# A change to a kernel

A Trainium2 kernel in raw Bass. Each change is traced through the code before it is run; then its result is given, and at the end why.

## The inputs

From the reference program:

~~~python
kernel_name = 'mk_adaln_d1_jaxref_r8_b6ec93'
~~~

The reference program's inputs, by name, type and shape:

~~~text
L0_attn_x: float32 [1, 2048, 128]
L0_attn_Wq: float32 [128, 1024]
L0_attn_bq: float32 [1024]
L0_attn_Wk: float32 [128, 256]
L0_attn_bk: float32 [256]
L0_attn_Wv: float32 [128, 256]
L0_attn_bv: float32 [256]
L0_attn_Wo: float32 [1024, 128]
L0_attn_bo: float32 [128]
L0_ffn_gate: float32 [128, 8]
L0_ffn_experts_w1: float32 [8, 128, 512]
L0_ffn_experts_w2: float32 [8, 512, 128]
L0_ffn_experts_w3: float32 [8, 128, 512]
L0_c: float32 [1, 128]
L0_wmod: float32 [128, 768]
~~~

## The kernel

This version passes the check below. Parts that the changes do not touch are left out, as marked.

~~~python
from contextlib import ExitStack
import numpy as np
import concourse.bass as bass
from concourse import mybir
ALU = mybir.AluOpType
ACT = mybir.ActivationFunctionType
AX = mybir.AxisListType
F32 = mybir.dt.float32
F32R = mybir.dt.float32r
BF16 = mybir.dt.bfloat16
P = 128
BANK = 512
HEAD = 64
HALF = HEAD // 2
LN_EPS = 1e-5
GATE_FLOOR = 0.25
MASKED = -1e30
ROPE_BASE = 10000.0
def rotary_tables(tokens):
    inv_freq = (1.0 / np.float32(ROPE_BASE) ** (np.arange(0, HEAD, 2, dtype=np.float32) / np.float32(HEAD)))
    angle = np.arange(tokens, dtype=np.float32)[:, None] * inv_freq.astype(np.float32)[None, :]
    cos, sin = np.cos(angle).astype(np.float32), np.sin(angle).astype(np.float32)
    return cos, np.concatenate([-sin, sin], 1)
def constants(tokens, experts):
    cos, sin = rotary_tables(tokens)
    row, col = np.arange(P)[:, None], np.arange(P)[None, :]
    earlier = np.arange(experts)[None, :] < np.arange(experts)[:, None]
    return {
        "k_cos": cos,
        "k_sin": sin,
        "k_ident": np.eye(P, dtype=np.float32),
        "k_causal": np.stack([np.where(col <= row, 0.0, MASKED), np.where(row <= col, 0.0, MASKED)], 1)
        .astype(np.float32),
        "k_earlier": np.broadcast_to(earlier.astype(np.float32).reshape(1, -1), (P, experts * experts)).copy(),
    }
def block_kernel(nc, x_in, Wq, bq, Wk, bk, Wv, bv, Wo, bo, gate, w1, w2, w3, c, wmod,
                 cos, sin, ident_in, causal_in, earlier_in, out):
    T, E = x_in.shape[1], x_in.shape[2]
    GROUPS = Wk.shape[1] // HEAD
    QH = Wq.shape[1] // HEAD // GROUPS
    PAIRS = QH // 2
    TILES = T // P
    QK = (QH + 1) * HEAD
    QKV = QK + HEAD
    NX, INNER = w1.shape[0], w1.shape[2]
    IT = INNER // P
    TB = BANK // P
    CHUNKS = TILES // TB
    SCALE = float(HEAD) ** -0.5
    assert E == P and SCALE == 0.125 and QH == 4
    PAIR_STEPS = range(CHUNKS * PAIRS)
    N_J = CHUNKS * PAIRS
    def spread(*lists):
        keyed = [(lo + (hi - lo) * (k + 0.5) / len(items), n, k, item)
                 for n, (items, lo, hi) in enumerate(lists) for k, item in enumerate(items)]
        return [item for *_, item in sorted(keyed, key=lambda x: x[:3])]
    def max_steps(J):
        ch = J % N_J // PAIRS
        steps = []
        for m in range(2):
            steps += [("max", J, m, t, b) for t in range(TB) for b in range(ch + 1)]
            steps.append(("qmax", J, m))
        return steps
    def prep_steps(ch):
        i = ch * TB
        return [("proj", i), ("proj", i + 1), ("low", i), ("proj", i + 2), ("low", i + 1), ("qk", i),
                ("proj", i + 3), ("low", i + 2), ("qk", i + 1), ("low", i + 3), ("qk", i + 2), ("qk", i + 3)]
    def tail_steps(J):
        steps = [("sum", J, m, piece) for m in range(2) for piece in range(4)]
        steps += [("sumT", J), ("inv", J), ("norm", J)]
        return steps + ([("out", J // PAIRS)] if J % PAIRS == PAIRS - 1 else [])
    next_maxima = [("qk", i) for i in range(TILES, TILES + TB)] + max_steps(N_J)
    i = TILES
    next_parts = [("proj", i), ("proj", i + 1), ("low", i), ("proj", i + 2), ("low", i + 1), ("proj", i + 3),
                  ("low", i + 2), ("low", i + 3)]
    lead_in = next_parts + next_maxima
    body = [("values",)]
    pending = []
    for J in PAIR_STEPS:
        ch = J // PAIRS
# ... lines 81 to 98 left out
    class Counts:
        def __init__(self, order):
            self.order = order
            self.at = {}
            number = {}
            for x in order:
                self.at[x] = number.setdefault(x[0], 0)
                number[x[0]] += 1
            self.number = number
            self.slot_at, self.engine_of = {}, []
            for x in order:
                for key, engine in {
                    "proj": [(x, "dve")], "qk": [(("q",) + x[1:], "act"), (("k",) + x[1:], "act")],
                    "max": [(x, "dve")], "qmax": [(x, "act")], "sumT": [(x, "dve")], "inv": [(x, "act")],
                    "out": [(x, "dve")],
                }.get(x[0], []):
                    self.slot_at[key] = len(self.engine_of)
                    self.engine_of.append(engine)
            self.vector_links = sum(1 for x in order if (x[0] == "qmax" and x[1] % N_J >= PAIRS)
                                    or (x[0] == "sum" and (x[1] >= PAIRS or x[3] in (0, 3))))
        def emptied(self, key):
            n = self.slot_at[key]
            return self.engine_of[n], self.engine_of[:n + 1].count(self.engine_of[n])
    QUADS = 7
    quad_of, quad_owner = {}, []
    for x in body:
        if x[0] == "s" and x[3] == 0:
            _, J, q, _, m = x
            if q < J // PAIRS or q == 0:
                quad_of[J, m, q] = len(quad_owner)
                quad_owner.append((J, m, q))
    with ExitStack() as ctx:
        def sb(name, shape, dt=F32):
            return ctx.enter_context(nc.sbuf_tensor(name, shape, dt))
        def sem(name):
            return ctx.enter_context(nc.semaphore(name))
        PS = ctx.enter_context(nc.psum_tensor("PS", [P, 8, BANK], F32))
        SCORES, RING, AV = 0, 4, 6
        ident = sb("ident", [P, P])
        ident16 = sb("ident16", [P, P], BF16)
        causal16 = sb("causal16", [P, 2, P], BF16)
        cos_sb = sb("cos_sb", [P, TILES, HALF])
        sin_sb = sb("sin_sb", [P, TILES, HEAD])
        wqkv = sb("wqkv", [P, GROUPS + 1, QKV])
        bqkv = sb("bqkv", [P, GROUPS + 1, QKV])
        wo_sb = sb("wo_sb", [P, GROUPS, PAIRS, E])
        c_sb = sb("c_sb", [P, 1])
        ones = sb("ones", [P, 1])
        gate_sb = sb("gate_sb", [P, NX])
        modcol = sb("modcol", [P, 4])
        gates = sb("gates", [P, 2, E])
        XA = sb("XA", [P, TILES, E])
        hT = sb("hT", [P, TILES, P])
        stats = sb("stats", [P, TILES, 6])
        moments = sb("moments", [P, TILES, 2])
        rstd = sb("rstd", [P, TILES])
        qkv_sb = sb("qkv_sb", [P, 2, QK])
# ... lines 156 to 158 left out
        q_split = sb("q_split", [P, TB, QH, 2, HEAD], F32R)
        k_split = sb("k_split", [P, TB, 2, P], F32R)
        q_max = sb("q_max", [P, 2, TB, QH, P], F32R)
        QT = sb("QT", [P, 2, QH, BANK], F32R)
        QMT = sb("QMT", [P, QH, BANK], F32R)
        KT = sb("KT", [P, 2, T], F32R)
        V = sb("V", [P, TILES, HEAD])
        V_next = sb("V_next", [P, TB, HEAD])
        part_max = sb("part_max", [P, TB, CHUNKS])
        inv_sum = sb("inv_sum", [P, TB * 2])
        inv_wide = sb("inv_wide", [P, TB, 2, HEAD])
        inv_sumT = sb("inv_sumT", [P, BANK])
        attnT = sb("attnT", [P, PAIRS, BANK])
        full = sb("full", [P, QUADS, TB, BANK])
        diag = sb("diag", [P, 2, TB, BANK])
        X = full[:, 0].rearrange("p a b -> p (a b)").rearrange("p (i e) -> p i e", e=E)
        wmod_sb = full[:, 1].rearrange("p a b -> p (a b)")[:, 0:6 * E]
        causal = full[:, 2, 0, 0:2 * P].rearrange("p (a b) -> p a b", b=P)
        silu_c, bo_sb, gate_bo = (full[:, 2, 1, n * P:(n + 1) * P] for n in range(3))
        gate_abs, gate_sign = (full[:, 2, 2, n * 2 * E:(n + 1) * 2 * E].rearrange("p (a b) -> p a b", b=E)
                               for n in range(2))
        hidden = full[:, 1:3]
        weights = full[:, 3:5].rearrange("p n a b -> p n (a b)")
        w1_sb, w3_sb = weights[:, :, 0:INNER], weights[:, :, INNER:2 * INNER]
# ... lines 183 to 198 left out
        dve_chain, silu_c_ready, mod_filled, mod_ready = (
            sem("dve_chain"), sem("silu_c_ready"), sem("mod_filled"), sem("mod_ready"))
        var_ready, std_ready, norm_ready = sem("var_ready"), sem("std_ready"), sem("norm_ready")
        norm_transposed, hT_ready = sem("norm_transposed"), sem("hT_ready")
        q_scaled = sem("q_scaled")
        proj_added, pool_chain, rotated_ready, pool_added = (
            sem("proj_added"), sem("pool_chain"), sem("rotated_ready"), sem("pool_added"))
        ring_filled, ring_act, ring_dve, vector_chain = (
            sem("ring_filled"), sem("ring_act"), sem("ring_dve"), sem("vector_chain"))
        max_ready, scores_ready, probs_ready, pv_done = (
            sem("max_ready"), sem("scores_ready"), sem("probs_ready"), sem("pv_done"))
        sum_ready, inv_ready, attn_ready = sem("sum_ready"), sem("inv_ready"), sem("attn_ready")
        engine_through, group_go, pads_ready, values_ready = (
            sem("engine_through"), sem("group_go"), sem("pads_ready"), sem("values_ready"))
        parts_ready, low_ready, q_max_ready = sem("parts_ready"), sem("low_ready"), sem("q_max_ready")
        router_filled, logits_ready, exp_logits, tok_w_ready = (
            sem("router_filled"), sem("logits_ready"), sem("exp_logits"), sem("tok_w_ready"))
        ld_w = [sem("ld_w0"), sem("ld_w1")]
        w2_ready = sem("w2_ready")
        gu_filled, silu_ready, hidden_ready = sem("gu_filled"), sem("silu_ready"), sem("hidden_ready")
        y_filled, y_added = sem("y_filled"), sem("y_added")
        stored = sem("stored")
        block = ctx.enter_context(nc.Block())
        POOL_OPS = 4
        def loop_sems(n):
            k = n.number
            return [
                (proj_added, k.get("proj", 0)), (pool_chain, POOL_OPS * k.get("proj", 0)),
                (rotated_ready, k.get("proj", 0)), (pool_added, k.get("poolsum", 0)),
                (ring_filled, len(n.engine_of)), (ring_act, n.engine_of.count("act")),
                (ring_dve, n.engine_of.count("dve")), (vector_chain, n.vector_links),
                (max_ready, k.get("qmax", 0)), (scores_ready, k.get("s", 0)), (probs_ready, k.get("s", 0)),
                (pv_done, k.get("pv", 0)), (sum_ready, k.get("sum", 0) // 4), (inv_ready, k.get("sumT", 0)),
                (attn_ready, k.get("norm", 0)), (values_ready, k.get("values", 0)),
                (parts_ready, k.get("low", 0)), (low_ready, k.get("low", 0)), (q_max_ready, k.get("low", 0)),
            ]
        ring_sem = {"act": ring_act, "dve": ring_dve}
        def ring_bank(n, width):
            return PS[:, RING + n % 2, 0:width]
        lead, loop = Counts(lead_in), Counts(body)
        UNITS = CHUNKS * IT
        @block.sync
        def _(sp):
            sp.dma_start(X[:], x_in[0].rearrange("(i p) e -> p i e", p=P)).then_inc(ld_x, 16)
            sp.dma_start(wmod_sb[:], wmod).then_inc(ld_mod, 16)
            sp.dma_start(c_sb[:], c.rearrange("a e -> e a")).then_inc(ld_mod, 16)
            sp.dma_start(ident[:], ident_in).then_inc(ld_const, 16)
            sp.dma_start(causal[:], causal_in).then_inc(ld_const, 16)
            sp.dma_start(bo_sb[:], bo.partition_broadcast(P)).then_inc(ld_const, 16)
# ... lines 248 to 257 left out
            def load_expert(e, b):
                sp.dma_start(w1_sb[:, b, :], w1[bass.ds(e, 1)].rearrange("o h i -> h (o i)")).then_inc(ld_w[b], 16)
                sp.dma_start(w3_sb[:, b, :], w3[bass.ds(e, 1)].rearrange("o h i -> h (o i)")).then_inc(ld_w[b], 16)
                sp.dma_start(w2_sb[:, b, :, :], w2[bass.ds(e, 1)].rearrange("o (t p) h -> p (o t) h", p=P))\
                  .then_inc(ld_w[b], 16)
            def end_walk(n):
                for s, count in loop_sems(n):
                    if count:
                        sp.wait_ge(s, count)
                sp.wait_ge(engine_through, 4)
                for s, count in loop_sems(n):
                    if count:
                        sp.sem_clear(s)
                sp.sem_clear(engine_through)
                sp.sem_inc(group_go, 1)
            end_walk(lead)
            with sp.Fori(0, GROUPS) as g:
                end_walk(loop)
            sp.dma_start(full[:, 5, 2, 0:NX * NX], earlier_in).then_inc(ld_router, 16)
            for b in range(2):
                load_expert(b, b)
# ... lines 279 to 287 left out
        def _(pool):
            chain = [0]
            def link(ins):
                chain[0] += 1
                ins.then_inc(pool_chain, 1)
                return chain[0]
            def gate_w2(b):
                nc.gpsimd.tensor_tensor(w2_gated[:, b], w2_sb[:, b],
                                        gates[:, 1:2, :].broadcast_to([P, IT, E]), ALU.mult).then_inc(w2_ready, 1)
            nc.gpsimd.memset(ones[:], 1.0)
            nc.gpsimd.memset(k_split[:, :, 1, HEAD:HEAD + 1].bitcast(F32), 1.0)
            nc.gpsimd.memset(k_split[:, :, 1, HEAD + 1:P].bitcast(F32), 0.0)
            nc.gpsimd.memset(q_max[:, :, :, :, HEAD + 1:P].bitcast(F32), 0.0)
            for r in range(1, TB):
                last = nc.gpsimd.memset(diag[:, :, r, 0:r * P], 0.0)
            last.then_inc(pads_ready, 1)
            pool.wait_ge(ld_attn, 240)
            def walk(n, ends):
                chain[0] = 0
                for x in n.order:
                    if x[0] == "proj":
                        rotary(n, x)
                    elif x[0] == "poolsum":
                        _, J, m, q = x
                        pool.wait_ge(pv_done, n.at["pv", J, q, 1] + 1)
                        if q > 1:
                            pool.wait_ge(pool_added, n.at["poolsum", J, m, q - 1] + 1)
                        a, b = quad_of[J, m, q] % QUADS, quad_of[J, m, q - 1] % QUADS
                        nc.gpsimd.tensor_tensor(full[:, a], full[:, a], full[:, b], ALU.add).then_inc(pool_added, 1)
                pool.sem_inc(engine_through, 1)
                pool.wait_ge(group_go, ends)
            def rotary(n, x):
                i = x[1] % TILES
                pool.wait_ge(proj_added, n.at[x] + 1)
                if n.at[x] >= 2:
                    pool.wait_ge(low_ready, n.at[x] - 1)
                    pool.wait_ge(q_max_ready, n.at[x] - 1)
                qk = qkv_sb[:, i % 2, :].rearrange("p (h n) -> p h n", n=HEAD)
                rc = rot_cos[:].rearrange("p (h n) -> p h n", n=HEAD)
                rs = rot_sin[:].rearrange("p (h n) -> p h n", n=HEAD)
                ro = rotated[:, i % 2].rearrange("p (h n) -> p h n", n=HEAD)
                halves = 2 * (QH + 1)
                link(nc.gpsimd.tensor_tensor(rot_cos[:].rearrange("p (h n) -> p h n", n=HALF),
                                             qkv_sb[:, i % 2, :].rearrange("p (h n) -> p h n", n=HALF),
                                             cos_sb[:, i:i + 1, :].broadcast_to([P, halves, HALF]), ALU.mult))
                for lo, hi in ((0, HALF), (HALF, HEAD)):
                    sn = sin_sb[:, i:i + 1, lo:hi].broadcast_to([P, QH + 1, HALF])
                    done = link(nc.gpsimd.tensor_tensor(rs[:, :, lo:hi], qk[:, :, HALF - lo:HEAD - lo], sn, ALU.mult))
                pool.wait_ge(pool_chain, done)
                done = link(nc.gpsimd.tensor_tensor(ro, rc, rs, ALU.add))
                assert chain[0] == POOL_OPS * (n.at[x] + 1)
                pool.wait_ge(pool_chain, done)
                pool.sem_inc(rotated_ready, 1)
            walk(lead, 1)
            with pool.Fori(0, GROUPS) as g:
                walk(loop, g + 2)
            def gate_w2(b):
                nc.gpsimd.tensor_tensor(w2_gated[:, b], w2_sb[:, b],
                                        gates[:, 1:2, :].broadcast_to([P, IT, E]), ALU.mult).then_inc(w2_ready, 1)
            pool.wait_ge(mod_ready, 1)
            for b in range(2):
                pool.wait_ge(ld_w[b], 48)
                gate_w2(b)
            with pool.Fori(0, NX // 2 - 1) as turn:
                e0 = turn * 2
                for b in range(2):
                    pool.wait_ge(ld_w[b], e0 * 24 + 96)
                    pool.wait_ge(y_filled, (e0 + b + 1) * CHUNKS)
                    gate_w2(b)
        @block.scalar
        def _(act):
            act.wait_ge(ld_mod, 32)
            nc.scalar.activation(silu_c[:], c_sb[:, 0:1].broadcast_to([P, P]), ACT.Silu).then_inc(silu_c_ready, 1)
            def norm(k):
                act.wait_ge(var_ready, k + 1)
                nc.scalar.activation(rstd[:], moments[:, :, 1], ACT.Sqrt).then_inc(std_ready, 1)
                if k == 0:
                    act.wait_ge(mod_ready, 1)
                for r in range(CHUNKS):
                    act.wait_ge(norm_transposed, k * CHUNKS + r + 1)
                    nc.scalar.activation(hT[:, r * TB:(r + 1) * TB, :].rearrange("p a b -> p (a b)"), PS[:, r, :],
                                         ACT.Identity, bias=modcol[:, 2 * k:2 * k + 1],
                                         scale=modcol[:, 2 * k + 1:2 * k + 2]).then_inc(hT_ready, 1)
            norm(0)
            def ring_to(n, dst, key, width, shape=None):
                slot = n.slot_at[key]
                act.wait_ge(ring_filled, slot + 1)
                src = PS[:, RING + slot % 2, 0:width]
                if shape:
                    src = src.rearrange("p (a b) -> p a b", a=shape)
                nc.scalar.activation(dst, src, ACT.Copy).then_inc(ring_act, 1)
            def exps(n, x):
                _, J, q, z, m = x
                ch = J // PAIRS
                b = SCORES + 2 * (n.at[x] % 2)
                if q < ch:
                    k = quad_of[J, m, q]
                    if z == 0 and k >= QUADS:
                        oJ, om, oq = quad_owner[k - QUADS]
                        if oq >= oJ // PAIRS - 1:
                            act.wait_ge(ring_filled, n.slot_at["sumT", oJ] + 1)
                        else:
                            act.wait_ge(pool_added, n.at["poolsum", oJ, om, oq + 1] + 1)
                    act.wait_ge(scores_ready, n.at[x] + 1)
                    nc.scalar.activation(full[:, k % QUADS, 2 * z:2 * z + 2, :].rearrange("p a b -> p (a b)"),
                                         PS[:, b:b + 2, :].rearrange("p a b -> p (a b)"), ACT.Exp)\
                      .then_inc(probs_ready, 1)
                else:
                    if z == 0 and J > 0:
                        act.wait_ge(pv_done, n.at["pv", J - 1, (J - 1) // PAIRS, 1] + 1)
                        act.wait_ge(sum_ready, 2 * (J - 1) + m + 1)
                    act.wait_ge(scores_ready, n.at[x] + 1)
                    for r in (2 * z, 2 * z + 1):
                        last = nc.scalar.activation(diag[:, m, r, r * P:BANK], PS[:, b + r % 2, r * P:BANK], ACT.Exp)
                    last.then_inc(probs_ready, 1)
            def round_parts(n, x):
                b, ch = x[1] % TB, x[1] // TB
                act.wait_ge(rotated_ready, n.at[x] + 1)
                if ("k", x[1] - TB) in n.slot_at:
                    act.wait_ge(ring_filled, n.slot_at["k", x[1] - TB] + 1)
                q = rotated[:, b % 2, 0:QH * HEAD].rearrange("p (h n) -> p h n", n=HEAD)
                k = rotated[:, b % 2, QH * HEAD:QK].unsqueeze(1).broadcast_to([P, 2, HEAD])
                nc.scalar.copy(q_split[:, b, :, 0, :], q)
                nc.scalar.copy(k_split[:, b, 0, :].rearrange("p (a n) -> p a n", a=2), k).then_inc(parts_ready, 1)
                nc.scalar.copy(q_max[:, ch % 2, b, :, 0:HEAD], q).then_inc(q_max_ready, 1)
            def walk(n, ends):
                for x in n.order:
                    if x[0] == "low":
                        round_parts(n, x)
                    elif x[0] == "qk":
                        i = x[1] % TILES
                        ch, t = divmod(i, TB)
                        ring_to(n, QT[:, ch % 2, :, t * P:(t + 1) * P], ("q",) + x[1:], QH * P, QH)
                        ring_to(n, KT[:, :, i * P:(i + 1) * P], ("k",) + x[1:], 2 * P, 2)
                    elif x[0] == "qmax":
                        ring_to(n, QMT[:, 2 * (x[1] % PAIRS) + x[2], :], x, BANK)
                    elif x[0] == "s":
                        exps(n, x)
                    elif x[0] == "values":
                        nc.scalar.copy(V[:, 0:TB, :], V_next[:]).then_inc(values_ready, 1)
                    elif x[0] == "inv":
                        if x[1] > 0:
                            act.wait_ge(attn_ready, x[1])
                        ring_to(n, inv_sumT[:], x, BANK)
                act.sem_inc(engine_through, 1)
                act.wait_ge(group_go, ends)
            act.wait_ge(pads_ready, 1)
            walk(lead, 1)
            with act.Fori(0, GROUPS) as g:
                walk(loop, g + 2)
            norm(1)
            act.wait_ge(logits_ready, 1)
            nc.scalar.activation(tok_w[:], logits[:], ACT.Exp).then_inc(exp_logits, 1)
            with act.Fori(0, NX // 2) as turn:
                e0 = turn * 2
                for u in range(2 * UNITS):
                    act.wait_ge(gu_filled, e0 * UNITS + u + 1)
                    nc.scalar.activation(silu_g[:, u % 2, :], PS[:, 2 * (u % 2), :], ACT.Silu).then_inc(silu_ready, 1)
        @block.vector
        def _(dve):
            chain = [0]
            def link(ins):
                chain[0] += 1
                ins.then_inc(dve_chain, 1)
                dve.wait_ge(dve_chain, chain[0])
            def norm(k, source):
                for i in range(TILES):
                    last = nc.vector.bn_stats(stats[:, i, :], source[:, i, :])
# ... lines 456 to 496 left out
            vlinks = [0]
            def vlink(ins):
                vlinks[0] += 1
                ins.then_inc(vector_chain, 1)
                dve.wait_ge(vector_chain, vlinks[0])
            def step(n, x, g):
                def ring_wait(key):
                    dve.wait_ge(ring_filled, n.slot_at[key] + 1)
                    return RING + n.slot_at[key] % 2
                kind = x[0]
                if kind == "proj":
                    i = x[1]
                    bank = ring_wait(x)
                    if n.at[x] >= 2:
                        dve.wait_ge(rotated_ready, n.at[x] - 1)
# ... lines 512 to 515 left out
                    nc.vector.tensor_tensor(v, PS[:, bank, QK:QKV],
                                            bqkv[:, bass.ds(g, 1), QK:QKV].rearrange("p o n -> p (o n)"), ALU.add)\
                      .then_inc(ring_dve, 1)
                elif kind == "low":
                    b = x[1] % TB
# ... lines 521 to 526 left out
                elif kind == "max":
                    _, J, m, t, b = x
                    ch = J % N_J // PAIRS
                    bank = ring_wait(x)
                    width = BANK if b < ch else (t + 1) * P
                    if ch == 0:
                        nc.vector.tensor_reduce(q_max[:, 0, t, 2 * (J % PAIRS) + m, HEAD:HEAD + 1],
                                                PS[:, bank, 0:width], AX.X, ALU.max, negate=True).then_inc(ring_dve, 1)
                    else:
                        nc.vector.reduce_max(part_max[:, t, b:b + 1], PS[:, bank, 0:width], AX.X).then_inc(ring_dve, 1)
                elif kind == "qmax":
                    _, J, m = x
                    ch = J % N_J // PAIRS
                    dve.wait_ge(ring_dve, n.emptied(("max", J, m, TB - 1, ch))[1])
                    if ch:
                        vlink(nc.vector.tensor_reduce(q_max[:, ch % 2, :, 2 * (J % PAIRS) + m, HEAD],
                                                      part_max[:, :, 0:ch + 1], AX.X, ALU.max, negate=True))
                    dve.sem_inc(max_ready, 1)
                elif kind == "sum":
                    _, J, m, piece = x
                    ch = J // PAIRS
                    acc = full[:, quad_of[J, m, max(ch - 1, 0)] % QUADS]
                    if piece == 0:
                        dve.wait_ge(probs_ready, n.at["s", J, ch, 1, m] + 1)
                        if ch:
                            dve.wait_ge(pv_done, n.at["pv", J, ch - 1, 1] + 1)
                        elif quad_of[J, m, 0] >= QUADS:
                            raise AssertionError("the ring of quads starts with chunk 0")
                        if ch > 1:
                            dve.wait_ge(pool_added, n.at["poolsum", J, m, ch - 1] + 1)
                    if piece < 2:
                        k = slice(2 * piece, 2 * piece + 2)
                        if ch:
                            vlink(nc.vector.tensor_tensor(acc[:, k], acc[:, k], diag[:, m, k], ALU.add))
                        elif piece == 0:
                            vlink(nc.vector.tensor_tensor(acc[:, 0:2], diag[:, m, 0:2], diag[:, m, 2:4], ALU.add))
                    elif piece == 2:
                        if ch:
                            vlink(nc.vector.tensor_tensor(acc[:, 0:2], acc[:, 0:2], acc[:, 2:4], ALU.add))
                    else:
                        vlink(nc.vector.tensor_tensor(acc[:, 0], acc[:, 0], acc[:, 1], ALU.add))
                        dve.sem_inc(sum_ready, 1)
                elif kind == "sumT":
                    bank = ring_wait(x)
                    nc.vector.reciprocal(inv_sum[:], PS[:, bank, 0:2 * TB]).then_inc(ring_dve, 1)
                    dve.wait_ge(ring_dve, n.emptied(x)[1])
                    nc.vector.tensor_copy(inv_wide[:].rearrange("p t m n -> p (t m) n"),
                                          inv_sum[:].unsqueeze(2).broadcast_to([P, TB * 2, HEAD])).then_inc(inv_ready, 1)
                elif kind == "norm":
                    J = x[1]
                    dve.wait_ge(ring_act, n.emptied(("inv", J))[1])
                    dve.wait_ge(pv_done, n.at["pv", J, J // PAIRS, 1] + 1)
                    nc.vector.tensor_tensor(attnT[:, J % PAIRS, :], PS[:, AV + J % 2, :], inv_sumT[:], ALU.mult)\
                      .then_inc(attn_ready, 1)
                elif kind == "out":
                    bank = ring_wait(x)
                    ch = x[1]
                    rows = XA[:, ch * TB:(ch + 1) * TB, :].rearrange("p a b -> p (a b)")
                    nc.vector.tensor_tensor(rows, rows, PS[:, bank, :], ALU.add).then_inc(ring_dve, 1)
            dve.wait_ge(pads_ready, 1)
            def walk(n, g, ends):
                vlinks[0] = 0
                for x in n.order:
                    step(n, x, g + 1 if x[0] == "proj" and x[1] >= TILES else g)
                dve.sem_inc(engine_through, 1)
                dve.wait_ge(group_go, ends)
# ... lines 593 to 623 left out
            def gate_up(e0, u):
                dve.wait_ge(silu_ready, e0 * UNITS + u + 1)
                ch, it = divmod(u, IT)
                nc.vector.tensor_tensor(hidden[:, ch % 2, it, :], silu_g[:, u % 2, :], PS[:, 2 * (u % 2) + 1, :],
                                        ALU.mult).then_inc(hidden_ready, 1)
            def add_expert(e0, ch):
                dve.wait_ge(y_filled, e0 * CHUNKS + ch + 1)
                e = e0 + ch // CHUNKS
                for t in range(TB):
                    i = ch % CHUNKS * TB + t
                    nc.vector.scalar_tensor_tensor(
                        out=XA[:, i, :], in0=PS[:, 4 + ch % 2, t * P:(t + 1) * P],
                        scalar=tok_wT[:, bass.ds(e, 1), i:i + 1].rearrange("p o t -> p (o t)"), in1=XA[:, i, :],
                        op0=ALU.mult, op1=ALU.add).then_inc(y_added, 1)
            with dve.Fori(0, NX // 2) as turn:
                e0 = turn * 2
# ... lines 640 to 646 left out
        def _(pe):
# ... lines 648 to 655 left out
            last.then_inc(mod_filled, 1)
            def norm(k):
                if k == 0:
                    pe.wait_ge(ld_const, 64)
                for r in range(CHUNKS):
                    pe.wait_ge(norm_ready, k * CHUNKS + r + 1)
                    for t in range(TB):
                        last = nc.tensor.transpose(PS[:, r, t * P:(t + 1) * P], X[:, r * TB + t, :], ident[:])
                    last.then_inc(norm_transposed, 1)
# ... lines 665 to 667 left out
            known = {}
            def need(s, value):
                if known.get(id(s), 0) < value:
                    known[id(s)] = value
                    pe.wait_ge(s, value)
            def step(n, x, g):
                def ring_bank(key):
                    k = n.slot_at[key]
                    if k >= 2:
                        engine = n.engine_of[k - 2]
                        need(ring_sem[engine], n.engine_of[:k - 1].count(engine))
                    return RING + k % 2
                def taken(key):
                    if key in n.slot_at:
                        engine, count = n.emptied(key)
                        need(ring_sem[engine], count)
                kind = x[0]
                if kind == "proj":
                    nc.tensor.matmul(PS[:, ring_bank(x), 0:QKV], hT[:, x[1] % TILES, :],
                                     wqkv[:, bass.ds(g, 1), :].rearrange("p o n -> p (o n)"),
                                     start=True, stop=True).then_inc(ring_filled, 1)
                elif kind == "qk":
                    i = x[1]
                    need(low_ready, n.at["low", i] + 1)
                    bank = ring_bank(("q", i))
                    for h in range(QH):
                        last = nc.tensor.transpose(PS[:, bank, h * P:(h + 1) * P],
                                                   q_split[:, i % TB, h].rearrange("p a b -> p (a b)").bitcast(F32),
                                                   ident[:])
                    last.then_inc(ring_filled, 1)
                    bank = ring_bank(("k", i))
                    for m in range(2):
                        last = nc.tensor.transpose(PS[:, bank, m * P:(m + 1) * P], k_split[:, i % TB, m].bitcast(F32),
                                                   ident[:])
                    last.then_inc(ring_filled, 1)
                elif kind == "max":
                    _, J, m, t, b = x
# ... lines 705 to 711 left out
                    if last_bank:
                        last = nc.tensor.matmul(PS[:, bank, w - P:w], ident16[:], causal16[:, 0, :],
                                                start=False, stop=True)
                    last.then_inc(ring_filled, 1)
                elif kind == "qmax":
                    _, J, m = x
# ... lines 718 to 721 left out
                    for t in range(TB):
                        last = nc.tensor.transpose(PS[:, bank, t * P:(t + 1) * P],
                                                   q_max[:, J // PAIRS % 2, t, 2 * (J % PAIRS) + m, :].bitcast(F32),
                                                   ident[:])
                    last.then_inc(ring_filled, 1)
                elif kind == "s":
                    _, J, q, z, m = x
# ... lines 729 to 745 left out
                elif kind == "pv":
# ... lines 747 to 750 left out
                    if q == 0 and z == 0 and J >= 2:
                        need(attn_ready, J - 1)
                    for r in (2 * z, 2 * z + 1):
                        kt = q * TB + r
                        q0 = r * P if q == ch else 0
                        for m in range(2):
                            pT = full[:, quad_of[J, m, q] % QUADS, r, :] if q < ch else diag[:, m, r, q0:BANK]
                            last = nc.tensor.matmul(PS[HEAD * m:HEAD * (m + 1), AV + J % 2, q0:BANK], V[:, kt, :],
                                                    pT, start=(kt == 0), stop=(kt == ch * TB + TB - 1))
                    last.then_inc(pv_done, 1)
                elif kind == "sumT":
                    J = x[1]
                    need(sum_ready, 2 * J + 2)
                    bank = ring_bank(x)
                    for t in range(TB):
                        for m in range(2):
                            acc = full[:, quad_of[J, m, max(J // PAIRS - 1, 0)] % QUADS, 0, t * P:(t + 1) * P]
                            last = nc.tensor.matmul(PS[:, bank, 2 * t + m:2 * t + m + 1], acc, ones[:],
                                                    start=True, stop=True)
                    last.then_inc(ring_filled, 1)
                elif kind == "inv":
                    J = x[1]
                    need(inv_ready, J + 1)
                    bank = ring_bank(x)
                    for t in range(TB):
                        last = nc.tensor.transpose(PS[:, bank, t * P:(t + 1) * P],
                                                   inv_wide[:, t].rearrange("p a b -> p (a b)"), ident[:])
                    last.then_inc(ring_filled, 1)
                elif kind == "out":
                    ch = x[1]
                    need(attn_ready, PAIRS * (ch + 1))
                    bank = ring_bank(x)
                    for t in range(TB):
                        for j in range(PAIRS):
                            last = nc.tensor.matmul(PS[:, bank, t * P:(t + 1) * P], attnT[:, j, t * P:(t + 1) * P],
                                                    wo_sb[:, bass.ds(g, 1), j, :].rearrange("p o n -> p (o n)"),
                                                    start=(j == 0), stop=(j == PAIRS - 1))
                    last.then_inc(ring_filled, 1)
            pe.wait_ge(pads_ready, 1)
            pe.wait_ge(q_scaled, 1)
            def walk(n, g, ends):
                known.clear()
                for x in n.order:
                    step(n, x, g + 1 if x[0] == "proj" and x[1] >= TILES else g)
                pe.sem_inc(engine_through, 1)
                pe.wait_ge(group_go, ends)
# ... lines 797 to 805 left out
            def gate_up(e0, u):
                b, it, ch = u // UNITS, u % IT, u % UNITS // IT
                if u % UNITS == 0:
                    pe.wait_ge(ld_w[b], e0 * 24 + 48)
                if u >= 2:
                    pe.wait_ge(hidden_ready, e0 * UNITS + u - 1)
                for m, w in enumerate((w1_sb, w3_sb)):
                    last = nc.tensor.matmul(PS[:, 2 * (u % 2) + m, :], w[:, b, it * P:(it + 1) * P],
                                            hT[:, ch * TB:(ch + 1) * TB, :].rearrange("p a b -> p (a b)"),
                                            start=True, stop=True)
                last.then_inc(gu_filled, 1)
# ... lines 817 to 837 left out
_INS = ["L0_attn_x", "L0_attn_Wq", "L0_attn_bq", "L0_attn_Wk", "L0_attn_bk", "L0_attn_Wv", "L0_attn_bv",
        "L0_attn_Wo", "L0_attn_bo", "L0_ffn_gate", "L0_ffn_experts_w1", "L0_ffn_experts_w2",
        "L0_ffn_experts_w3", "L0_c", "L0_wmod"]
_OUTS = [((1, 2048, 128), "float32")]
def kernel(**inputs):
# ... lines 843 to 850 left out
    for name, a in laid.items():
        arrays[f"in_{name}_dram"] = a
        args.append(nc.dram_tensor(f"in_{name}_dram", a.shape, _mybir.dt.from_np(a.dtype), kind="ExternalInput").ap())
    for i, (shape, dtype) in enumerate(_OUTS):
        dt = _mybir.dt.from_np(_np.dtype(dtype))
        args.append(nc.dram_tensor(f"out_{i}_dram", shape, dt, kind="ExternalOutput").ap())
# ... lines 857 to 860 left out
~~~

## The check

Each version is built for the chip and then run in the instruction-level simulator with its race detector on. The run must end, and the outputs must be finite and agree with the reference within bounds. A version can fail by a data race, a semaphore race, a deadlock, NaN or inf, wrong values, a read of memory that it has not written, or a refusal by the build. The simulator fills memory that was never written with NaN and refuses most reads of bytes that still belong to an earlier tile.

## Change 1, to the kernel above

~~~diff
--- before.py
+++ after.py
@@ -66,8 +66,9 @@
         return [("proj", i), ("proj", i + 1), ("low", i), ("proj", i + 2), ("low", i + 1), ("qk", i),
                 ("proj", i + 3), ("low", i + 2), ("qk", i + 1), ("low", i + 3), ("qk", i + 2), ("qk", i + 3)]
     def tail_steps(J):
-        steps = [("sum", J, m, piece) for m in range(2) for piece in range(4)]
-        steps += [("sumT", J), ("inv", J), ("norm", J)]
+        steps = [("poolsum", J, m, J // PAIRS) for m in range(2)]
+        steps += [("sum", J, m, piece) for m in range(2) for piece in range(3)]
+        steps += [("rowsum", J), ("inverse", J), ("norm", J)]
         return steps + ([("out", J // PAIRS)] if J % PAIRS == PAIRS - 1 else [])
     next_maxima = [("qk", i) for i in range(TILES, TILES + TB)] + max_steps(N_J)
     i = TILES
@@ -109,13 +110,14 @@
             for x in order:
                 for key, engine in {
                     "proj": [(x, "dve")], "qk": [(("q",) + x[1:], "act"), (("k",) + x[1:], "act")],
-                    "max": [(x, "dve")], "qmax": [(x, "act")], "sumT": [(x, "dve")], "inv": [(x, "act")],
+                    "max": [(x, "dve")], "qmax": [(x, "act")], "rowsum": [(x, "dve")],
                     "out": [(x, "dve")],
                 }.get(x[0], []):
                     self.slot_at[key] = len(self.engine_of)
                     self.engine_of.append(engine)
-            self.vector_links = sum(1 for x in order if (x[0] == "qmax" and x[1] % N_J >= PAIRS)
-                                    or (x[0] == "sum" and (x[1] >= PAIRS or x[3] in (0, 3))))
+            self.vector_links = sum((x[0] == "qmax" and x[1] % N_J >= PAIRS)
+                                    + (x[0] == "sum" and x[1] >= PAIRS and x[3] == 1) + 2 * (x[0] == "inverse")
+                                    for x in order)
         def emptied(self, key):
             n = self.slot_at[key]
             return self.engine_of[n], self.engine_of[:n + 1].count(self.engine_of[n])
@@ -143,7 +145,7 @@
         bqkv = sb("bqkv", [P, GROUPS + 1, QKV])
         wo_sb = sb("wo_sb", [P, GROUPS, PAIRS, E])
         c_sb = sb("c_sb", [P, 1])
-        ones = sb("ones", [P, 1])
+        ones = sb("ones", [P, HEAD])
         gate_sb = sb("gate_sb", [P, NX])
         modcol = sb("modcol", [P, 4])
         gates = sb("gates", [P, 2, E])
@@ -165,9 +167,9 @@
         V = sb("V", [P, TILES, HEAD])
         V_next = sb("V_next", [P, TB, HEAD])
         part_max = sb("part_max", [P, TB, CHUNKS])
-        inv_sum = sb("inv_sum", [P, TB * 2])
-        inv_wide = sb("inv_wide", [P, TB, 2, HEAD])
-        inv_sumT = sb("inv_sumT", [P, BANK])
+        sum_cols = sb("sum_cols", [P, BANK])
+        inv_cols = sb("inv_cols", [P, BANK // 32])
+        inv_rows = sb("inv_rows", [P, BANK])
         attnT = sb("attnT", [P, PAIRS, BANK])
         full = sb("full", [P, QUADS, TB, BANK])
         diag = sb("diag", [P, 2, TB, BANK])
@@ -207,7 +209,7 @@
             sem("ring_filled"), sem("ring_act"), sem("ring_dve"), sem("vector_chain"))
         max_ready, scores_ready, probs_ready, pv_done = (
             sem("max_ready"), sem("scores_ready"), sem("probs_ready"), sem("pv_done"))
-        sum_ready, inv_ready, attn_ready = sem("sum_ready"), sem("inv_ready"), sem("attn_ready")
+        sum_ready, attn_ready = sem("sum_ready"), sem("attn_ready")
         engine_through, group_go, pads_ready, values_ready = (
             sem("engine_through"), sem("group_go"), sem("pads_ready"), sem("values_ready"))
         parts_ready, low_ready, q_max_ready = sem("parts_ready"), sem("low_ready"), sem("q_max_ready")
@@ -228,7 +230,7 @@
                 (ring_filled, len(n.engine_of)), (ring_act, n.engine_of.count("act")),
                 (ring_dve, n.engine_of.count("dve")), (vector_chain, n.vector_links),
                 (max_ready, k.get("qmax", 0)), (scores_ready, k.get("s", 0)), (probs_ready, k.get("s", 0)),
-                (pv_done, k.get("pv", 0)), (sum_ready, k.get("sum", 0) // 4), (inv_ready, k.get("sumT", 0)),
+                (pv_done, k.get("pv", 0)), (sum_ready, k.get("sum", 0) // 3),
                 (attn_ready, k.get("norm", 0)), (values_ready, k.get("values", 0)),
                 (parts_ready, k.get("low", 0)), (low_ready, k.get("low", 0)), (q_max_ready, k.get("low", 0)),
             ]
@@ -309,11 +311,27 @@
                         rotary(n, x)
                     elif x[0] == "poolsum":
                         _, J, m, q = x
-                        pool.wait_ge(pv_done, n.at["pv", J, q, 1] + 1)
+                        ch = J // PAIRS
                         if q > 1:
                             pool.wait_ge(pool_added, n.at["poolsum", J, m, q - 1] + 1)
-                        a, b = quad_of[J, m, q] % QUADS, quad_of[J, m, q - 1] % QUADS
-                        nc.gpsimd.tensor_tensor(full[:, a], full[:, a], full[:, b], ALU.add).then_inc(pool_added, 1)
+                        if q < ch:
+                            pool.wait_ge(pv_done, n.at["pv", J, q, 1] + 1)
+                            a, b = quad_of[J, m, q] % QUADS, quad_of[J, m, q - 1] % QUADS
+                            nc.gpsimd.tensor_tensor(full[:, a], full[:, a], full[:, b], ALU.add)\
+                              .then_inc(pool_added, 1)
+                            continue
+                        pool.wait_ge(probs_ready, n.at["s", J, ch, 1, m] + 1)
+                        acc = full[:, quad_of[J, m, max(ch - 1, 0)] % QUADS]
+                        if ch:
+                            pool.wait_ge(pv_done, n.at["pv", J, ch - 1, 1] + 1)
+                            for r in range(TB):
+                                last = nc.gpsimd.tensor_tensor(acc[:, r, r * P:BANK], acc[:, r, r * P:BANK],
+                                                               diag[:, m, r, r * P:BANK], ALU.add)
+                        else:
+                            for r in range(0, TB, 2):
+                                last = nc.gpsimd.tensor_tensor(acc[:, r // 2, r * P:BANK], diag[:, m, r, r * P:BANK],
+                                                               diag[:, m, r + 1, r * P:BANK], ALU.add)
+                        last.then_inc(pool_added, 1)
                 pool.sem_inc(engine_through, 1)
                 pool.wait_ge(group_go, ends)
             def rotary(n, x):
@@ -385,7 +403,7 @@
                     if z == 0 and k >= QUADS:
                         oJ, om, oq = quad_owner[k - QUADS]
                         if oq >= oJ // PAIRS - 1:
-                            act.wait_ge(ring_filled, n.slot_at["sumT", oJ] + 1)
+                            act.wait_ge(ring_filled, n.slot_at["rowsum", oJ] + 1)
                         else:
                             act.wait_ge(pool_added, n.at["poolsum", oJ, om, oq + 1] + 1)
                     act.wait_ge(scores_ready, n.at[x] + 1)
@@ -395,7 +413,7 @@
                 else:
                     if z == 0 and J > 0:
                         act.wait_ge(pv_done, n.at["pv", J - 1, (J - 1) // PAIRS, 1] + 1)
-                        act.wait_ge(sum_ready, 2 * (J - 1) + m + 1)
+                        act.wait_ge(pool_added, n.at["poolsum", J - 1, m, (J - 1) // PAIRS] + 1)
                     act.wait_ge(scores_ready, n.at[x] + 1)
                     for r in (2 * z, 2 * z + 1):
                         last = nc.scalar.activation(diag[:, m, r, r * P:BANK], PS[:, b + r % 2, r * P:BANK], ACT.Exp)
@@ -425,10 +443,6 @@
                         exps(n, x)
                     elif x[0] == "values":
                         nc.scalar.copy(V[:, 0:TB, :], V_next[:]).then_inc(values_ready, 1)
-                    elif x[0] == "inv":
-                        if x[1] > 0:
-                            act.wait_ge(attn_ready, x[1])
-                        ring_to(n, inv_sumT[:], x, BANK)
                 act.sem_inc(engine_through, 1)
                 act.wait_ge(group_go, ends)
             act.wait_ge(pads_ready, 1)
@@ -547,36 +561,29 @@
                     ch = J // PAIRS
                     acc = full[:, quad_of[J, m, max(ch - 1, 0)] % QUADS]
                     if piece == 0:
-                        dve.wait_ge(probs_ready, n.at["s", J, ch, 1, m] + 1)
-                        if ch:
-                            dve.wait_ge(pv_done, n.at["pv", J, ch - 1, 1] + 1)
-                        elif quad_of[J, m, 0] >= QUADS:
-                            raise AssertionError("the ring of quads starts with chunk 0")
-                        if ch > 1:
-                            dve.wait_ge(pool_added, n.at["poolsum", J, m, ch - 1] + 1)
-                    if piece < 2:
-                        k = slice(2 * piece, 2 * piece + 2)
-                        if ch:
-                            vlink(nc.vector.tensor_tensor(acc[:, k], acc[:, k], diag[:, m, k], ALU.add))
-                        elif piece == 0:
-                            vlink(nc.vector.tensor_tensor(acc[:, 0:2], diag[:, m, 0:2], diag[:, m, 2:4], ALU.add))
-                    elif piece == 2:
-                        if ch:
-                            vlink(nc.vector.tensor_tensor(acc[:, 0:2], acc[:, 0:2], acc[:, 2:4], ALU.add))
+                        dve.wait_ge(pool_added, n.at["poolsum", J, m, ch] + 1)
+                    if ch == 0:
+                        if piece == 2:
+                            nc.vector.tensor_tensor(acc[:, 0, 2 * P:BANK], acc[:, 0, 2 * P:BANK],
+                                                    acc[:, 1, 2 * P:BANK], ALU.add).then_inc(sum_ready, 1)
+                    elif piece < 2:
+                        ins = nc.vector.tensor_tensor(acc[:, piece], acc[:, piece], acc[:, piece + 2], ALU.add)
+                        if piece == 1:
+                            vlink(ins)
                     else:
-                        vlink(nc.vector.tensor_tensor(acc[:, 0], acc[:, 0], acc[:, 1], ALU.add))
-                        dve.sem_inc(sum_ready, 1)
-                elif kind == "sumT":
-                    bank = ring_wait(x)
-                    nc.vector.reciprocal(inv_sum[:], PS[:, bank, 0:2 * TB]).then_inc(ring_dve, 1)
-                    dve.wait_ge(ring_dve, n.emptied(x)[1])
-                    nc.vector.tensor_copy(inv_wide[:].rearrange("p t m n -> p (t m) n"),
-                                          inv_sum[:].unsqueeze(2).broadcast_to([P, TB * 2, HEAD])).then_inc(inv_ready, 1)
+                        nc.vector.tensor_tensor(acc[:, 0], acc[:, 0], acc[:, 1], ALU.add).then_inc(sum_ready, 1)
+                elif kind == "inverse":
+                    J = x[1]
+                    bank = ring_wait(("rowsum", J))
+                    nc.vector.transpose(sum_cols[:], PS[:, bank, :]).then_inc(ring_dve, 1)
+                    dve.wait_ge(ring_dve, n.emptied(("rowsum", J))[1])
+                    vlink(nc.vector.reciprocal(inv_cols[:], sum_cols[:, 0:BANK:32]))
+                    vlink(nc.vector.transpose(inv_rows[:].rearrange("p (a b) -> p a b", b=32),
+                                              inv_cols[:].unsqueeze(2).broadcast_to([P, BANK // 32, 32])))
                 elif kind == "norm":
                     J = x[1]
-                    dve.wait_ge(ring_act, n.emptied(("inv", J))[1])
                     dve.wait_ge(pv_done, n.at["pv", J, J // PAIRS, 1] + 1)
-                    nc.vector.tensor_tensor(attnT[:, J % PAIRS, :], PS[:, AV + J % 2, :], inv_sumT[:], ALU.mult)\
+                    nc.vector.tensor_tensor(attnT[:, J % PAIRS, :], PS[:, AV + J % 2, :], inv_rows[:], ALU.mult)\
                       .then_inc(attn_ready, 1)
                 elif kind == "out":
                     bank = ring_wait(x)
@@ -758,23 +765,14 @@
                             last = nc.tensor.matmul(PS[HEAD * m:HEAD * (m + 1), AV + J % 2, q0:BANK], V[:, kt, :],
                                                     pT, start=(kt == 0), stop=(kt == ch * TB + TB - 1))
                     last.then_inc(pv_done, 1)
-                elif kind == "sumT":
+                elif kind == "rowsum":
                     J = x[1]
                     need(sum_ready, 2 * J + 2)
                     bank = ring_bank(x)
-                    for t in range(TB):
-                        for m in range(2):
-                            acc = full[:, quad_of[J, m, max(J // PAIRS - 1, 0)] % QUADS, 0, t * P:(t + 1) * P]
-                            last = nc.tensor.matmul(PS[:, bank, 2 * t + m:2 * t + m + 1], acc, ones[:],
-                                                    start=True, stop=True)
-                    last.then_inc(ring_filled, 1)
-                elif kind == "inv":
-                    J = x[1]
-                    need(inv_ready, J + 1)
-                    bank = ring_bank(x)
-                    for t in range(TB):
-                        last = nc.tensor.transpose(PS[:, bank, t * P:(t + 1) * P],
-                                                   inv_wide[:, t].rearrange("p a b -> p (a b)"), ident[:])
+                    for m in range(2):
+                        acc = full[:, quad_of[J, m, max(J // PAIRS - 1, 0)] % QUADS, 0, :]
+                        last = nc.tensor.matmul(PS[HEAD * m:HEAD * (m + 1), bank, :], ones[:], acc,
+                                                start=True, stop=True)
                     last.then_inc(ring_filled, 1)
                 elif kind == "out":
                     ch = x[1]
~~~

### Trace

1. Hunks in order.
- `tail_steps`: a `poolsum` at q = ch per m; `sum` has 3 pieces; `rowsum` and `inverse` replace `sumT` and `inv`.
- `Counts`: one DVE ring slot for `rowsum`, none for `inv`; new `vector_links`.
- Buffers: `ones` becomes [P, 64]; `sum_cols`, `inv_cols`, `inv_rows` replace three.
- Semaphores: `inv_ready` goes; `sum_ready` counts sum // 3.
- Pool: adds `diag` into `acc`.
- ACT: two waits changed, the `inv` copy gone.
- DVE: new sum, `inverse`, `norm` on `inv_rows`.
- PE: `rowsum` as two matmuls.

2. Step order. The old tail had 8 + 3 = 11 items, and the new one has 2 + 6 + 3 = 11, so `spread` gives the same positions. The poolsums sit at 0 and 1, ahead of their sums at 2..7. The code that places the earlier poolsums and the tails is left out (lines 81 to 98).

3. Counts. `n.at["poolsum", ...]` counts every poolsum in `order`, and each one increments `pool_added` once: the q < ch branch on its one add, the q = ch branch through `last`. `loop_sems` takes `k.get("poolsum", 0)`, which includes the new ones. `sum_ready`: per J, 2 × 3 pieces // 3 = 2; DVE increments once per m at piece 2, in both branches. PE needs 2J + 2. These agree.

4. `vector_chain`. For ch = 0 no sum links; for ch > 0 only piece 1 calls `vlink`. `inverse` links twice. The formula gives 1 for `x[3] == 1` with `x[1] >= PAIRS`, and 2 per `inverse`. `qmax` links only if ch > 0, as counted. The end-of-walk clear therefore sees the exact count.

5. Pool add, ch = 0 (J = 0, m = 0). Does it read every query's keys once? r = 0: `acc[:, 0, 0:512]` = diag[0] + diag[1]; diag[1][0:128] is the zero pad. r = 2: `acc[:, 1, 256:512]` = diag[2][256:] + diag[3][256:]; diag[3][256:384] lies in its pad 0:384. The pads were written by Pool and `pads_ready` gates ACT, whose `probs_ready` Pool waits for, so they are ordered. DVE piece 2 adds acc[1, 256:] into acc[0, 256:], never touching unwritten acc[1, 0:256]. PE reads row 0 only. Complete.

6. Pool add, ch = 1 and ch = 3. For ch = 1, q = 1 takes no own wait; acc is quad 0 written by Exp, and `probs_ready` of the later s covers it. `pv_done` at (J, 0, 1) covers PE's reads before overwriting. For ch = 3, q = 3 waits for poolsum q = 2, whose result is in quad 2 = acc. Rows r = 0..3 add diag from r·128; the part skipped is the zero pad. DVE then does acc0 += acc2, acc1 += acc3, acc0 += acc1, with `vlink` on piece 1. Is piece 0 covered by that wait? The queue of VectorE is strict FIFO by the Trainium skill's PSUM page, and piece 1's completion follows piece 0's. No stale read is found.

7. Could Pool wait on itself for ever? `pool.wait_ge(pool_added, n.at["poolsum", J, m, q - 1] + 1)` needs the q - 1 item ahead of tail item 1 for m = 1, where DVE formerly met the same need at item 4. The earlier poolsum's place is in the unseen lines. It depends on pv (J, ch-1, 1), and the tail belongs to the finished J; nothing printed shows it late. This remains a residual risk.

8. diag reuse. ACT for s(J, ch, 0, m) waits for pv_done of J - 1 and `pool_added` of poolsum J - 1, m. Pool is now the only other reader of diag, since DVE reads only acc. The poolsum items sit earlier in the tail than the old final sums (0 and 1 against 3 and 7), so this wait is met no later in body order. Closed.

9. Quad reuse. `oq >= oJ // PAIRS - 1` waits for rowsum's `ring_filled`, which follows `sum_ready` and hence DVE's last access. Lower oq waits for poolsum oq + 1, the last reader of that quad. Quads of ch = 0 are the first four, below 7, as the removed assertion confirmed in the passing code.

10. First writer of early quads. DVE wrote acc for J = 0 before; Pool does now, and `full[:, 0]` aliases `X`, `full[:, 2]` the setup tables. PE's transposes of X precede its scores, which reach Pool through `scores_ready` and `probs_ready`. DVE's setup reads before the lead walk precede the first `group_go`, which Pool waits for. DVE lines 456 to 496 and 593 to 623 are left out; a DVE read of an alias between lead and loop would lose its program order against Pool, but none is printed.

11. `rowsum`. lhsT `ones` [128, 64], rhs acc row 0 [128, 512]; output [64, 512] fp32 = 2048 bytes, one bank. It starts at partitions 0 and 64, so the quadrants are disjoint, and `start=True` clears only written quadrants by the Trainium skill's PSUM page. Every row in half m holds S_m. `ones` is memset in full on Pool before `pads_ready`, which PE waits for.

12. `inverse`. DVE transposes 32×32 blocks: sum_cols[32a+i, 32b+j] = S[32b+i]. The stride-32 slice gives 512/32 = 16 columns, matching `inv_cols`. The second transpose reads [P, 16, 32] with step 0: in[32a+i, b, j] = 1/S[32b+i], so out[32a+i, 32b+j] = 1/S[32b+j]. Partitions 0..63 carry m = 0 and 64..127 m = 1, the layout of `PS[HEAD * m ...]` in AV. PSUM is read as fp32 and the outputs are in SBUF. Only one tensor input comes from PSUM. Whether the builder takes fp32 and a step of 0 in this transpose, the Trainium skill does not say; shapes agree on both sides.

13. Order inside `inverse`. The first transpose increments `ring_dve`, and `emptied(("rowsum", J))` is waited for before reciprocal; both later results are linked, and `norm` follows them. `sum_cols` and `inv_rows` have only DVE users, and their next writes follow completed links. All elements of all three are written before being read. Sums are positive, so no division by zero is seen.

14. Removed waits. `norm` lost `ring_act`, which protected `inv_sumT`; the link replaces it. attnT against PE's `out`: DVE's own `out` step waits for PE's `ring_filled` before the next tail's norm. AV keeps `pv_done` and `need(attn_ready, J - 1)`. Ring reuse follows `engine_of` by itself, with rowsum emptied by DVE.

15. Space: 4160 new bytes against 4128 removed, plus 252 for `ones`: 284 bytes more. The full total cannot be formed.

16. No fault follows from the printed lines. The riskiest new access is Pool's in-place add into `acc`, closed by `probs_ready`, `pv_done`, the previous `pool_added` and DVE's wait at piece 0. Residual risks are the unseen poolsum placement, unseen DVE setup reads, and the broadcast transpose. The forecast is a pass.

Verdict before the run: it passes the check (chance of passing: 77 in 100).

### Result

The version failed with a data race.

~~~text
RaceCondition: Single-core race (core 0)
READ(sum_cols) without proper synchronization with prior op WRITE(sum_cols) which is DVE instruction #160, but this READ is only synchronized with DVE instructions through #159.
Prior Instruction I-1474 : DVE StreamTranspose wait:S[ring_filled]>=54 out=[dt.float32@sum_cols_set:[[512, 128], [1, 512]]] in=[dt.float32@PS_set+2560:[[4096, 128], [1, 512]]]  update:S[ring_dve]++1
Current Instruction I-1476 : DVE Reciprocal wait:S[ring_dve]>=40 out=[dt.float32@inv_cols_set:[[16, 128], [1, 16]]] in=[dt.float32@sum_cols_set:[[512, 128], [32, 16]]]  update:S[vector_chain]++1
~~~

## Trying a fix

DVE's Reciprocal I-1476 waits for `ring_dve` >= 40 but gets synchronization only through DVE #159, while I-1474, the transpose that writes `sum_cols`, is #160. `Counts` gives the bank its slot at the `rowsum` step; `ring_filled` >= 54 means slot 53, whose `emptied` count is 40. The change lets DVE drain that slot only in the separate `inverse` step. A later-slot DVE drain between them, likely a `max` placed by left-out lines, supplies increment 40 first. The same count lets PE's `ring_bank` refill slot 55 over the undrained sums. The slip is `ring_wait(("rowsum", J))` under `kind == "inverse"`. A repair can drain in slot order. Moving transpose and wait to `rowsum` cures both readers of the count; a link on the transpose would cure only `sum_cols`.

~~~diff
--- before.py
+++ after.py
@@ -573,9 +573,9 @@
                     else:
                         nc.vector.tensor_tensor(acc[:, 0], acc[:, 0], acc[:, 1], ALU.add).then_inc(sum_ready, 1)
+                elif kind == "rowsum":
+                    bank = ring_wait(x)
+                    nc.vector.transpose(sum_cols[:], PS[:, bank, :]).then_inc(ring_dve, 1)
+                    dve.wait_ge(ring_dve, n.emptied(x)[1])
                 elif kind == "inverse":
-                    J = x[1]
-                    bank = ring_wait(("rowsum", J))
-                    nc.vector.transpose(sum_cols[:], PS[:, bank, :]).then_inc(ring_dve, 1)
-                    dve.wait_ge(ring_dve, n.emptied(("rowsum", J))[1])
                     vlink(nc.vector.reciprocal(inv_cols[:], sum_cols[:, 0:BANK:32]))
                     vlink(nc.vector.transpose(inv_rows[:].rearrange("p (a b) -> p a b", b=32),
~~~

DVE now empties each `rowsum` slot at its own place in the order, so count 40 includes that transpose, and PE's slot-55 wait means an empty bank. `inverse` keeps its two links, and `sum_cols` is rewritten only after the linked reciprocal. No semaphore total or buffer changes. The blocking wait has the position the old `sumT` wait had, so a deadlock is unlikely. Residual risks are the unseen poolsum placement and a later race or wrong value that this fault hid. Chance of passing: 86 in 100.

The patched version passed the check.

The pass confirms that draining the slot at `rowsum` closes the race, and no second fault shows; the patched version was not run on a chip. It is a cure, because DVE now increments `ring_dve` in slot order. It gives up letting DVE do other items before it waits for the `rowsum` bank. Making `rowsum` and `inverse` one item would also serve. That a `max` stood between them remains a guess at left-out lines.

## Why change 1 failed

The deciding rule is in `emptied`: it counts an engine's slots in schedule order, so its value names the right drain only if that engine increments in the same order. Before the change, DVE emptied `sumT` within the `sumT` step, and ACT emptied the separate slot of `inv` within the `inv` step.

A chip could be harmed too. The Trainium skill's VectorE page says that the DRAIN does not make a same-engine read-after-write safe, and by the code PE could refill the bank before the transpose reads it (not run).

The trace in hindsight. Step 13 went wrong: "`emptied(("rowsum", J))` is waited for before reciprocal". It assumed that this count belongs to the transpose above it and never compared slot order with DVE's increment order. Step 14 repeats this in "Ring reuse follows `engine_of` by itself, with rowsum emptied by DVE"; that holds only when the orders agree. Step 16's "No fault follows from the printed lines" rests on both, and its list of residual risks leaves this pairing out.

Steps 1 and 2 had the clue. Step 1 named `rowsum` and `inverse` as separate items and step 2 counted them among those placed by `spread`, but neither asked what may fall between them. The changed DVE code has no branch for `rowsum`, while its `inverse` branch empties a slot that another item filled. Lines 81 to 98 hide the exact neighbour, but the broken pairing is printed. The patched version restores the pairing and keeps both items.

The byte sum of step 15, 284 bytes more, recounts correctly.

To carry over. When a change splits the filling and the emptying of a ring slot into two schedule items, and wait values come from counting slots in schedule order, check that the emptying engine still increments in slot order, with no drain of a later slot by that same engine between the two items.
